# Two adaptive-norm attention layers followed by a gated feed-forward block

A Trainium2 kernel in raw Bass, and a series of changes to it. Each change is traced through the code, then its result is given.

The kernel issues separate instruction streams to Sync, Pool, Scalar, Vector and Tensor, and orders them by semaphores alone. After a setup phase that computes the modulation vectors, each compute engine runs a first loop over `B = 4` samples holding two attention layers, whose residual results go to `x1` and then `x2`. A second loop over the samples does the last layer norm, the two feed-forward matmuls with a GELU between them, and the final gated sum. All matmul results share the eight banks of `ps`, so the counts guard banks as well as data. Inside Vector, `seq` and `step` raise a counter and wait on it where one instruction reads what the one before wrote.

## The inputs

The reference program's inputs, by name, type and shape:

~~~text
x: float32 [4, 256, 256]
cond_2048: float32 [4, 256]
mask_1x1xSxS_ff0: float32 [1, 1, 256, 256]
L0_cond_W_ada: float32 [512, 256]
L0_cond_b_ada: float32 [512]
L0_cond_Wq: float32 [256, 256]
L0_cond_Wkd: float32 [64, 256]
L0_cond_Wku: float32 [64, 64]
L0_cond_Wvu: float32 [64, 64]
L0_cond_Wo: float32 [256, 256]
L1_cond_Wqkv: float32 [768, 256]
L1_cond_q_bias: float32 [256]
L1_cond_v_bias: float32 [256]
L1_cond_scale_mul_log: float32 [1, 16, 1, 1]
L1_cond_Wproj: float32 [256, 256]
L1_cond_bproj: float32 [256]
L1_cond_Wada: float32 [1536, 256]
L1_cond_bada: float32 [1536]
L1_cond_Wfc1: float32 [1024, 256]
L1_cond_bfc1: float32 [1024]
L1_cond_Wfc2: float32 [256, 1024]
L1_cond_bfc2: float32 [256]
~~~

## The kernel

This version passes the check below.

~~~python
import concourse.bass as bass
from concourse import mybir
from contextlib import ExitStack
B, T, C = 4, 256, 256
P = 128
NT, NC = T // P, C // P
H, D, HKV = 16, 16, 4
GROUP = 4
NG = H // GROUP
HID = 4 * C
NF = HID // P
SLOT = 64
STACK = 3 * D
KVW = HKV * D
QK0 = C + KVW
W0 = C + 2 * KVW
NEG = -1e30
LOWEST = -3e38
LN0_EPS, LN1_EPS = 1e-5, 1e-6
ADA0, ADA1 = 4, 8
NADA = ADA0 + ADA1
SB = 0
TB = 2
OB = 6
MB = 7
S_USES = (3, 4)
FILLS = (5, 8)
def build(nc, x, condT, w_adaT, w_ada1T, b_adaT, b_gamma, wqT, wkd, wkuvT, woT, wqkvT, q_bias, v_bias,
          scale_log, wprojT, bproj, wfc1T, bfc1T, wfc2T, bfc2, bias_q, bias_k, ident_d, rope_d, hide_q_d,
          hide_k_d, sel_d, out):
    f32, f32r, bf16 = mybir.dt.float32, mybir.dt.float32r, mybir.dt.bfloat16
    ALU, ACT, AX = mybir.AluOpType, mybir.ActivationFunctionType, mybir.AxisListType
    ctx = ExitStack()
    with ctx:
        def sb(name, shape, dt=f32):
            return ctx.enter_context(nc.sbuf_tensor(name, shape, dt))
        def sem(name):
            return ctx.enter_context(nc.semaphore(name))
        condT_sb = sb("condT_sb", [P, NC, B])
        w_ada_sb = sb("w_ada_sb", [P, NC, 2 * C])
        w_ada1_sb = sb("w_ada1_sb", [P, NC, 6 * C])
        b_ada_sb = sb("b_ada_sb", [P, NADA])
        b_gamma_sb = sb("b_gamma_sb", [P, 2 * C])
        w0_sb = sb("w0_sb", [P, NC, W0])
        wkd_sb = sb("wkd_sb", [64, C])
        wkuv_sb = sb("wkuv_sb", [64, 2 * KVW])
        wo_sb = sb("wo_sb", [P, NC, C])
        wqkv_sb = sb("wqkv_sb", [P, NC, 3 * C])
        wproj_sb = sb("wproj_sb", [P, NC, C])
        wfc1_sb = sb("wfc1_sb", [P, NC, HID])
        wfc2_sb = sb("wfc2_sb", [P, NF, C])
        bfc1_sb = sb("bfc1_sb", [P, NF])
        qv_bias_sb = sb("qv_bias_sb", [P, 2, C])
        out_bias_sb = sb("out_bias_sb", [P, 2, C])
        scale_sb = sb("scale_sb", [P, H])
        ident = sb("ident", [P, P])
        ident_b = sb("ident_b", [P, P], bf16)
        ident_r = sb("ident_r", [P, P], f32r)
        rope = sb("rope", [P, NT, 2, D])
        hide_f = sb("hide_f", [P, 2, 384])
        hide_q = sb("hide_q", [P, 384], bf16)
        hide_k = sb("hide_k", [P, 384], bf16)
        sel_f = sb("sel_f", [2 * GROUP, GROUP, P])
        sel = sb("sel", [2 * GROUP, GROUP, P], f32r)
        bias_f = sb("bias_f", [P, 2, NT, T])
        bias_hi = sb("bias_hi", [P, 2, NT, T], f32r)
        bias_lo = sb("bias_lo", [P, 2, NT, T], f32r)
        silu_e = sb("silu_e", [P, NC, B])
        silu_d = sb("silu_d", [P, NC, B])
        silu_r = sb("silu_r", [P, NC, B])
        siluT = sb("siluT", [P, NC, B])
        silu_b = sb("silu_b", [P, NC, B, P])
        adaT = sb("adaT", [P, NADA, B])
        gamma = sb("gamma", [P, B, 2, C])
        sm_l = sb("sm_l", [P, H])
        sm = sb("sm", [P, H])
        x_in = sb("x_in", [P, NT, C])
        x1 = sb("x1", [P, NT, C])
        x1b = sb("x1b", [P, NT, C])
        bg = sb("bg", [P, C])
        x2 = sb("x2", [P, B, NT, C])
        ada_now = sb("ada_now", [P, NADA])
        stats = sb("stats", [P, NT, 6])
        mv = sb("mv", [P, NT, 2])
        wait_here = sb("wait_here", [P, 1])
        var_eps = sb("var_eps", [P, NT])
        rstd = sb("rstd", [P, NT])
        minus_half = sb("minus_half", [P, 2 * H])
        xn = sb("xn", [P, NT, C])
        hT = sb("hT", [P, NC, T])
        qk = sb("qk", [P, NT, 2 * C])
        qk_a = sb("qk_a", [P, NT, 2 * C])
        qk_b = sb("qk_b", [P, NT, 2 * C])
        ss = sb("ss", [P, NT, 2 * H])
        ss_min = sb("ss_min", [P, NT, 2 * H])
        rs = sb("rs", [P, NT, 2 * H])
        stack1 = sb("stack1", [P, NT, 2 * H, SLOT])
        stack = [stack1[:, :, 0:H + HKV, :], stack1[:]]
        qkT1 = sb("qkT1", [P, H, T], f32r)
        qkT = [qkT1[:, 0:(H + HKV) // 2, :], qkT1[:]]
        vaug = [sb("vaug0", [P, NT, HKV, 2 * D]), sb("vaug1", [P, NT, H, 2 * D])]
        negmax = sb("negmax", [P, H, NT])
        m_parts = sb("m_parts", [P, NG, NT, GROUP, 2])
        mT = sb("mT", [2 * GROUP, 2, 3 * P], f32r)
        prob = sb("prob", [P, 2, GROUP, 2 * T])
        oT_raw = sb("oT_raw", [P, T])
        den = sb("den", [P, NT, GROUP])
        o = sb("o", [P, NT, C])
        oT = sb("oT", [P, NC, T])
        scaled = sb("scaled", [P, NT, C])
        gT = prob[:].rearrange("p a h q -> p (a h q)")[:, 0:NF * T].rearrange("p (f q) -> p f q", f=NF)
        x2b = sb("x2b", [P, NT, C])
        y = sb("y", [P, 2, NT, C])
        ps = ctx.enter_context(nc.psum_tensor("ps", [P, 8, 512], f32))
        cond_in, consts_in, late_in = sem("cond_in"), sem("consts_in"), sem("late_in")
        mlp_in = sem("mlp_in")
        silu_exp, silu_ready, sm_ready = sem("silu_exp"), sem("silu_ready"), sem("sm_ready")
        dve_setup, sm_min = sem("dve_setup"), sem("sm_min")
        setup_mm, setup_dve, pads_set = sem("setup_mm"), sem("setup_dve"), sem("pads_set")
        x_loaded = sem("x_loaded")
        def two(name):
            return [sem(name + "0"), sem(name + "1")]
        dve_seq, pool_seq = sem("dve_seq"), sem("pool_seq")
        xn_ready, xnT_done, hT_ready = two("xn_ready"), two("xnT_done"), two("hT_ready")
        proj_in_done, raw_ready, stack_ready = two("proj_in_done"), sem("raw_ready"), two("stack_ready")
        k1_ready, q1_ready = sem("k1_ready"), sem("q1_ready")
        squares_ready, ss_ready, rs_ready = sem("squares_ready"), sem("ss_ready"), sem("rs_ready")
        var_ready, rstd_ready = two("var_ready"), two("rstd_ready")
        var2_ready, rstd2_ready = sem("var2_ready"), sem("rstd2_ready")
        fill_done, fill_act, fill_dve = two("fill_done"), two("fill_act"), two("fill_dve")
        s_done, max_done, m_ready = two("s_done"), two("max_done"), two("m_ready")
        mT_done, mT_ready, st_done, exp_done = two("mT_done"), two("mT_ready"), two("st_done"), two("exp_done")
        av_done, oT_evac, otr_done, o_ready = two("av_done"), two("oT_evac"), two("otr_done"), two("o_ready")
        oc_done, oc_ready, proj_done, x_ready = two("oc_done"), two("oc_ready"), two("proj_done"), two("x_ready")
        x1b_ready, scaled_ready = sem("x1b_ready"), sem("scaled_ready")
        ln2_seq, xn2_ready, xn2T_done, h2T_ready = sem("ln2_seq"), sem("xn2_ready"), sem("xn2T_done"), sem("h2T_ready")
        fc1_done, gelu_done, fc2_done, y_ready = sem("fc1_done"), sem("gelu_done"), sem("fc2_done"), sem("y_ready")
        x2b_ready, y_stored = sem("x2b_ready"), sem("y_stored")
        DVE_SEQ = 43
        SETUP_MM = 10
        COND_IN, CONSTS_IN, LATE_IN, MLP_IN = 5 * 16, 11 * 16, 11 * 16, 4 * 16
        block = ctx.enter_context(nc.Block())
        x_v = x.rearrange("b (t p) c -> b p t c", p=P)
        out_v = out.rearrange("b (t p) c -> b p t c", p=P)
        def wide(w):
            return w.rearrange("(k p) n -> p k n", p=P)
        def rows(v):
            return v.partition_broadcast(P)
        @block.sync
        def _(sp):
            sp.dma_start(condT_sb[:], condT.rearrange("(k p) b -> p k b", p=P)).then_inc(cond_in, 16)
            sp.dma_start(x_in[:], x_v[0]).then_inc(x_loaded, 16)
            sp.dma_start(ident[:], ident_d).then_inc(consts_in, 16)
            sp.dma_start(w_ada_sb[:], wide(w_adaT)).then_inc(cond_in, 16)
            sp.dma_start(w_ada1_sb[:], wide(w_ada1T)).then_inc(cond_in, 16)
            sp.dma_start(b_ada_sb[:], b_adaT).then_inc(cond_in, 16)
            sp.dma_start(b_gamma_sb[:], rows(b_gamma)).then_inc(cond_in, 16)
            sp.dma_start(wkd_sb[:], wkd).then_inc(consts_in, 16)
            sp.dma_start(wkuv_sb[:], wkuvT).then_inc(consts_in, 16)
            sp.dma_start(w0_sb[:, :, 0:C], wide(wqT)).then_inc(consts_in, 16)
            sp.dma_start(rope[:], rope_d.rearrange("(t p) a d -> p t a d", p=P)).then_inc(consts_in, 16)
            sp.dma_start(hide_f[:, 0, :], hide_q_d).then_inc(consts_in, 16)
            sp.dma_start(hide_f[:, 1, :], hide_k_d).then_inc(consts_in, 16)
            sp.dma_start(sel_f[:], sel_d).then_inc(consts_in, 16)
            sp.dma_start(wo_sb[:], wide(woT)).then_inc(consts_in, 16)
            sp.dma_start(bias_f[:, 0], bias_q.rearrange("(t p) k -> p t k", p=P)).then_inc(consts_in, 16)
            sp.dma_start(bias_f[:, 1], bias_k.rearrange("(t p) k -> p t k", p=P)).then_inc(consts_in, 16)
            with sp.Fori(1, B) as i:
                sp.wait_ge(x_ready[0], i * NT)
                sp.dma_start(x_in[:], x_v[i]).then_inc(x_loaded, 16)
            with sp.Fori(0, B) as i:
                sp.wait_ge(y_ready, i * NT + NT)
                sp.dma_start(out_v[i], y[:, 0]).then_inc(y_stored, 16)
            sp.wait_ge(y_stored, B * 16)
        @block.gpsimd
        def _(pool):
            pool.memset(stack1[:, :, :, STACK:SLOT], 0.0).then_inc(pads_set, 1)
            for v in vaug:
                pool.memset(v[:, :, :, D:2 * D], 1.0).then_inc(pads_set, 1)
            pool.memset(minus_half[:], -0.5).then_inc(pads_set, 1)
            pool.wait_ge(pads_set, 4)
            def inverse_root(i, ready, done):
                pool.wait_ge(ready, i + 1)
                pool.tensor_tensor(rstd[:], var_eps[:], minus_half[:, 0:NT], ALU.pow).then_inc(done, 1)
            with pool.Fori(0, B) as i:
                inverse_root(i, var_ready[0], rstd_ready[0])
                inverse_root(i, var_ready[1], rstd_ready[1])
                pool.wait_ge(x_ready[0], i * NT + NT)
                pool.tensor_tensor(bg[:], out_bias_sb[:, 0], gamma[:, i, 0, :], ALU.mult).then_inc(pool_seq, 1)
                pool.wait_ge(pool_seq, i + 1)
                pool.tensor_tensor(x1b[:], x1[:], bg[:].unsqueeze(1).to_broadcast([P, NT, C]),
                                   ALU.add).then_inc(x1b_ready, 1)
                for t in range(NT):
                    pool.wait_ge(ss_ready, i * NT + t + 1)
                    pool.tensor_tensor(rs[:, t, :], ss_min[:, t, :], minus_half[:], ALU.pow).then_inc(rs_ready, 1)
            with pool.Fori(0, B) as i:
                inverse_root(i, var2_ready, rstd2_ready)
                pool.wait_ge(y_ready, i * NT)
                pool.wait_ge(x_ready[1], i * NT + NT)
                pool.tensor_tensor(bg[:], out_bias_sb[:, 1], gamma[:, i, 1, :], ALU.mult).then_inc(pool_seq, 1)
                pool.wait_ge(pool_seq, B + i + 1)
                pool.tensor_tensor(x2b[:], x2[:, i], bg[:].unsqueeze(1).to_broadcast([P, NT, C]),
                                   ALU.add).then_inc(x2b_ready, 1)
        @block.scalar
        def _(act):
            act.dma_start(scale_sb[:], rows(scale_log)).then_inc(late_in, 16)
            act.dma_start(wqkv_sb[:, 0, :], wqkvT[0:P, :]).then_inc(late_in, 16)
            act.dma_start(wqkv_sb[:, 1, :], wqkvT[P:C, :]).then_inc(late_in, 16)
            act.dma_start(qv_bias_sb[:, 0], rows(q_bias)).then_inc(late_in, 16)
            act.dma_start(qv_bias_sb[:, 1], rows(v_bias)).then_inc(late_in, 16)
            act.dma_start(out_bias_sb[:, 0], rows(bproj)).then_inc(late_in, 16)
            act.dma_start(out_bias_sb[:, 1], rows(bfc2)).then_inc(late_in, 16)
            act.dma_start(wproj_sb[:], wide(wprojT)).then_inc(late_in, 16)
            act.dma_start(bfc1_sb[:], bfc1T).then_inc(late_in, 16)
            act.dma_start(wfc1_sb[:], wide(wfc1T)).then_inc(late_in, 16)
            act.dma_start(wfc2_sb[:], wide(wfc2T)).then_inc(late_in, 16)
            act.wait_ge(cond_in, COND_IN)
            nc.scalar.activation(silu_e[:], condT_sb[:], ACT.Exp, scale=-1.0).then_inc(silu_exp, 1)
            act.wait_ge(sm_min, 1)
            nc.scalar.activation(sm[:], sm_l[:], ACT.Exp).then_inc(sm_ready, 1)
            def attention(i, L):
                act.wait_ge(xnT_done[L], i + 1)
                for c in range(NC):
                    scale, shift = (c, 2 + c) if L == 0 else (ADA0 + c, ADA0 + 4 + c)
                    nc.scalar.activation(hT[:, c, :], ps[:, MB, c * T:(c + 1) * T], ACT.Identity,
                                         bias=ada_now[:, shift:shift + 1],
                                         scale=ada_now[:, scale:scale + 1]).then_inc(hT_ready[L], 1)
                for t in range(NT):
                    act.wait_ge(proj_in_done[L], i * NT + t + 1)
                    if L == 0:
                        nc.scalar.activation(vaug[0][:, t, :, 0:D],
                                             ps[:, SB + t, QK0:W0].rearrange("p (g d) -> p g d", d=D), ACT.Copy)
                        nc.scalar.activation(qk[:, t, 0:QK0], ps[:, SB + t, 0:QK0],
                                             ACT.Copy).then_inc(raw_ready, 1)
                    else:
                        nc.scalar.activation(qk[:, t, C:2 * C], ps[:, 2 * t, C:2 * C],
                                             ACT.Copy).then_inc(k1_ready, 1)
                if L == 1:
                    for t in range(NT):
                        act.wait_ge(k1_ready, i * NT + t + 1)
                        act.wait_ge(q1_ready, i * NT + t + 1)
                        nc.scalar.activation(qk_a[:, t, :], qk[:, t, :], ACT.Square).then_inc(squares_ready, 1)
                for n in range(0, FILLS[L], 2):
                    act.wait_ge(fill_done[L], i * FILLS[L] + n + 1)
                    nc.scalar.activation(qkT[L][:, 2 * FILL_ORDER[L][n]:2 * FILL_ORDER[L][n] + 2, :],
                                         ps[:, FILL_BANK[L][n], :], ACT.Copy).then_inc(fill_act[L], 1)
                cols = 3 * P if L == 0 else 2 * T
                for g in range(NG):
                    width = 3 * P if L == 0 else T
                    act.wait_ge(mT_done[L], i * NG + g + 1)
                    nc.scalar.activation(mT[:, g % 2, 0:width], ps[0:2 * GROUP, MB, 0:width],
                                         ACT.Copy).then_inc(mT_ready[L], 1)
                    for p in range(2):
                        n = 2 * g + p
                        if p == 0 and g >= 2:
                            act.wait_ge(av_done[L], i * NG + g - 1)
                        act.wait_ge(st_done[L], i * 2 * NG + n + 1)
                        nc.scalar.activation(prob[:, g % 2, 2 * p:2 * p + 2, 0:cols],
                                             ps[:, TB + 2 * p:TB + 2 * p + 2, 0:cols], ACT.Exp,
                                             scale=D ** -0.5 if L == 0 else 1.0).then_inc(exp_done[L], 1)
                act.wait_ge(oc_done[L], i + 1)
                nc.scalar.activation(oT[:], ps[:, MB, :], ACT.Copy).then_inc(oc_ready[L], 1)
            with act.Fori(0, B) as i:
                attention(i, 0)
                attention(i, 1)
            with act.Fori(0, B) as i:
                act.wait_ge(xn2T_done, i + 1)
                for c in range(NC):
                    nc.scalar.activation(hT[:, c, :], ps[:, MB, c * T:(c + 1) * T], ACT.Identity,
                                         bias=ada_now[:, ADA0 + 6 + c:ADA0 + 7 + c],
                                         scale=ada_now[:, ADA0 + 2 + c:ADA0 + 3 + c]).then_inc(h2T_ready, 1)
                for f in range(NF):
                    act.wait_ge(fc1_done, i * NF + f + 1)
                    nc.scalar.activation(gT[:, f, :], ps[:, 2 + f % 4, 0:T], ACT.Gelu_apprx_tanh,
                                         bias=bfc1_sb[:, f:f + 1]).then_inc(gelu_done, 1)
        @block.vector
        def _(dve):
            n = [0]
            def seq(i, ins):
                n[0] += 1
                ins.then_inc(dve_seq, 1)
                dve.wait_ge(dve_seq, i * DVE_SEQ + n[0])
            setup = [0]
            def done(ins):
                setup[0] += 1
                ins.then_inc(dve_setup, 1)
                dve.wait_ge(dve_setup, setup[0])
            dve.wait_ge(silu_exp, 1)
            done(nc.vector.tensor_scalar(silu_d[:], silu_e[:], 1.0, None, ALU.add))
            done(nc.vector.reciprocal(silu_r[:], silu_d[:]))
            done(nc.vector.tensor_tensor(siluT[:], condT_sb[:], silu_r[:], ALU.mult))
            nc.vector.tensor_copy(silu_b[:], siluT[:].unsqueeze(3).to_broadcast([P, NC, B, P])).then_inc(silu_ready, 1)
            dve.wait_ge(consts_in, CONSTS_IN)
            nc.vector.tensor_copy(ident_b[:], ident[:]).then_inc(setup_dve, 1)
            nc.vector.tensor_copy(ident_r[:], ident[:]).then_inc(setup_dve, 1)
            nc.vector.tensor_copy(hide_q[:], hide_f[:, 0, :]).then_inc(setup_dve, 1)
            nc.vector.tensor_copy(hide_k[:], hide_f[:, 1, :]).then_inc(setup_dve, 1)
            nc.vector.tensor_copy(sel[:], sel_f[:]).then_inc(setup_dve, 1)
            done(nc.vector.tensor_scalar(bias_f[:], bias_f[:], LOWEST, None, ALU.max))
            done(nc.vector.tensor_copy(bias_hi[:], bias_f[:]))
            nc.vector.tensor_tensor(bias_lo[:], bias_f[:], bias_hi[:].bitcast(f32), ALU.subtract).then_inc(setup_dve, 1)
            dve.wait_ge(late_in, LATE_IN)
            nc.vector.tensor_scalar(sm_l[:], scale_sb[:], 4.605170185988092, None, ALU.min).then_inc(sm_min, 1)
            dve.wait_ge(setup_mm, 1)
            done(nc.vector.tensor_tensor(adaT[:], ps[:, 0, 0:NADA * B].rearrange("p (a b) -> p a b", b=B),
                                         b_ada_sb[:].unsqueeze(2).to_broadcast([P, NADA, B]), ALU.add))
            for first, count in ((0, 2), (ADA0, 4)):
                done(nc.vector.tensor_scalar(adaT[:, first:first + count, :], adaT[:, first:first + count, :],
                                             1.0, None, ALU.add))
            dve.wait_ge(setup_mm, 2)
            nc.vector.tensor_copy(w0_sb[:, :, C:W0], ps[:, 1, 0:NC * 2 * KVW].rearrange("p (k n) -> p k n", k=NC))\
                .then_inc(setup_dve, 1)
            for b in range(B):
                dve.wait_ge(setup_mm, 3 + b)
                done(nc.vector.tensor_tensor(gamma[:, b].rearrange("p a c -> p (a c)"), ps[:, 2 + b, :],
                                             b_gamma_sb[:], ALU.add))
            dve.wait_ge(sm_ready, 1)
            dve.wait_ge(pads_set, 3)
            def layernorm(i, src, eps, step, to_pool, from_pool, ready):
                for t in range(NT):
                    last = nc.vector.bn_stats(stats[:, t, :], src(t))
                step(last)
                nc.vector.memset(wait_here[:], 0.0)
                for t in range(NT):
                    last = nc.vector.bn_aggr(mv[:, t, :], stats[:, t, :])
                step(last)
                nc.vector.tensor_scalar(var_eps[:], mv[:, :, 1], eps, None, ALU.add).then_inc(to_pool, 1)
                dve.wait_ge(from_pool, i + 1)
                for t in range(NT):
                    nc.vector.tensor_scalar(xn[:, t, :], src(t), mv[:, t, 0:1], rstd[:, t:t + 1],
                                            ALU.subtract, ALU.mult).then_inc(ready, 1)
            def put_stack(i, L, t, source, dst, hi2, lo_at):
                hi = dst(0)
                seq(i, nc.vector.tensor_copy(hi.bitcast(f32r), source))
                nc.vector.tensor_copy(dst(hi2), hi)
                return nc.vector.tensor_tensor(dst(lo_at), source, hi, ALU.subtract)
            def head_views(L, t, first, count, at):
                return stack[L][:, t, first:first + count, at * D:(at + 1) * D]
            def attention(i, L):
                src = (lambda t: x_in[:, t, :]) if L == 0 else (lambda t: x1[:, t, :])
                layernorm(i, src, LN0_EPS if L == 0 else LN1_EPS, lambda s: seq(i, s), var_ready[L],
                          rstd_ready[L], xn_ready[L])
                if L == 1:
                    for t in range(NT):
                        dve.wait_ge(proj_in_done[1], i * NT + t + 1)
                        nc.vector.tensor_tensor(vaug[1][:, t, :, 0:D],
                                                ps[:, 2 * t + 1, 0:C].rearrange("p (h d) -> p h d", d=D),
                                                qv_bias_sb[:, 1].rearrange("p (h d) -> p h d", d=D), ALU.add)
                        dve.wait_ge(k1_ready, i * NT + t + 1)
                        nc.vector.tensor_tensor(qk[:, t, 0:C], ps[:, 2 * t, 0:C], qv_bias_sb[:, 0],
                                                ALU.add).then_inc(q1_ready, 1)
                for t in range(NT):
                    if L == 0:
                        nh = H + HKV
                        dve.wait_ge(raw_ready, i * NT + t + 1)
                        xv = qk[:, t, 0:QK0].rearrange("p (h d) -> p h d", d=D)
                        av = qk_a[:, t, 0:QK0].rearrange("p (h d) -> p h d", d=D)
                        bv = qk_b[:, t, 0:QK0].rearrange("p (h d) -> p h d", d=D)
                        cos = rope[:, t, 0, :].unsqueeze(1).to_broadcast([P, nh, D])
                        nc.vector.tensor_tensor(av, xv, cos, ALU.mult)
                        for lo, hi in ((0, D // 2), (D // 2, 0)):
                            sin = rope[:, t, 1, lo:lo + D // 2].unsqueeze(1).to_broadcast([P, nh, D // 2])
                            last = nc.vector.tensor_tensor(bv[:, :, lo:lo + D // 2], xv[:, :, hi:hi + D // 2], sin,
                                                           ALU.mult)
                        seq(i, last)
                        seq(i, nc.vector.tensor_tensor(av, av, bv, ALU.add))
                        for a in range(2):
                            src_q = qk_a[:, t, 0:C].rearrange("p (g a r d) -> p g a r d", a=2, r=4, d=D)[:, :, a]
                            dst_q = stack[0][:, t, 0:H, :].rearrange("p (g r a) s -> p g r a s", a=2, r=4)[:, :, :, a, :]
                            seq(i, nc.vector.tensor_copy(dst_q[:, :, :, 0:D].bitcast(f32r), src_q))
                            nc.vector.tensor_copy(dst_q[:, :, :, 2 * D:3 * D], dst_q[:, :, :, 0:D])
                            nc.vector.tensor_tensor(dst_q[:, :, :, D:2 * D], src_q, dst_q[:, :, :, 0:D], ALU.subtract)
                        src_k = qk_a[:, t, C:QK0].rearrange("p (h d) -> p h d", d=D)
                        k_at = (0, H, HKV)
                    else:
                        dve.wait_ge(squares_ready, i * NT + t + 1)
                        seq(i, nc.vector.tensor_reduce(ss[:, t, :], qk_a[:, t, :].rearrange("p (h d) -> p h d", d=D),
                                                       AX.X, ALU.add))
                        nc.vector.tensor_scalar(ss_min[:, t, :], ss[:, t, :], 1e-24, None, ALU.max)\
                            .then_inc(ss_ready, 1)
                        dve.wait_ge(rs_ready, i * NT + t + 1)
                        seq(i, nc.vector.tensor_tensor(rs[:, t, 0:H], rs[:, t, 0:H], sm[:], ALU.mult))
                        seq(i, nc.vector.tensor_tensor(
                            qk_b[:, t, :].rearrange("p (h d) -> p h d", d=D),
                            qk[:, t, :].rearrange("p (h d) -> p h d", d=D),
                            rs[:, t, :].unsqueeze(2).to_broadcast([P, 2 * H, D]), ALU.mult))
                        src_q = qk_b[:, t, 0:C].rearrange("p (h d) -> p h d", d=D)
                        put_stack(i, 1, t, src_q, lambda at: head_views(1, t, 0, H, at), 2, 1)
                        src_k = qk_b[:, t, C:2 * C].rearrange("p (h d) -> p h d", d=D)
                        k_at = (1, H, H)
                    put_stack(i, L, t, src_k, lambda at: head_views(L, t, k_at[1], k_at[2], at), 1, 2)\
                        .then_inc(stack_ready[L], 1)
                for m in range(1, FILLS[L], 2):
                    dve.wait_ge(fill_done[L], i * FILLS[L] + m + 1)
                    nc.vector.tensor_copy(qkT[L][:, 2 * FILL_ORDER[L][m]:2 * FILL_ORDER[L][m] + 2, :],
                                          ps[:, FILL_BANK[L][m], :].rearrange("p (j t) -> p j t", j=2))\
                        .then_inc(fill_dve[L], 1)
                def maxima(g):
                    for u in range(S_USES[L]):
                        s = S_USES[L] * g + u
                        dve.wait_ge(s_done[L], i * S_USES[L] * NG + s + 1)
                        if L == 0 and u == 0:
                            heads, t, nh = GROUP * g, 0, GROUP
                        elif L == 0:
                            heads, t, nh = GROUP * g + 2 * (u - 1), 1, 2
                        else:
                            heads, t, nh = GROUP * g + 2 * (u // 2), u % 2, 2
                        nc.vector.tensor_reduce(negmax[:, heads:heads + nh, t],
                                                ps[:, SB + s % 2, :].rearrange("p (h k) -> p h k", h=nh),
                                                AX.X, ALU.max, negate=True).then_inc(max_done[L], 1)
                    dve.wait_ge(max_done[L], i * S_USES[L] * NG + S_USES[L] * (g + 1))
                    nm = negmax[:, GROUP * g:GROUP * (g + 1), :].rearrange("p h t -> p t h")
                    seq(i, nc.vector.tensor_copy(m_parts[:, g, :, :, 0].bitcast(f32r), nm))
                    nc.vector.tensor_tensor(m_parts[:, g, :, :, 1], nm, m_parts[:, g, :, :, 0],
                                            ALU.subtract).then_inc(m_ready[L], 1)
                def divide(g):
                    dve.wait_ge(otr_done[L], i * NG + g + 1)
                    ov = ps[:, MB, 0:2 * P].rearrange("p (t h s) -> p t h s", t=NT, h=GROUP)
                    seq(i, nc.vector.reciprocal(den[:], ov[:, :, :, D]))
                    for t in range(NT):
                        og = o[:, t, g * GROUP * D:(g + 1) * GROUP * D]
                        ogv, ovv = og.rearrange("p (h d) -> p h d", d=D), ov[:, t, :, 0:D]
                        dv = den[:, t, :].unsqueeze(2).to_broadcast([P, GROUP, D])
                        if L == 1:
                            ogv = og.rearrange("p (b a d) -> p a b d", a=2, d=D)
                            ovv = ovv.rearrange("p (a b) d -> p a b d", a=2)
                            dv = den[:, t, :].rearrange("p (a b) -> p a b", a=2).unsqueeze(3)\
                                .to_broadcast([P, 2, 2, D])
                        last = nc.vector.tensor_tensor(ogv, ovv, dv, ALU.mult)
                    last.then_inc(o_ready[L], 1)
                def evacuate(g):
                    dve.wait_ge(av_done[L], i * NG + g + 1)
                    nc.vector.tensor_copy(oT_raw[:], ps[:, OB, 0:T]).then_inc(oT_evac[L], 1)
                maxima(0)
                for g in range(NG):
                    if g + 1 < NG:
                        maxima(g + 1)
                    if g >= 2:
                        divide(g - 2)
                    if g >= 1:
                        evacuate(g - 1)
                divide(NG - 2)
                evacuate(NG - 1)
                divide(NG - 1)
            with dve.Fori(0, B) as i:
                n[0] = 0
                dve.wait_ge(x_loaded, i * 16 + 16)
                seq(i, nc.vector.tensor_copy(ada_now[:], adaT[:, :, i]))
                attention(i, 0)
                for t in range(NT):
                    dve.wait_ge(proj_done[0], i * NT + t + 1)
                    nc.vector.tensor_tensor(x1[:, t, :], x_in[:, t, :], ps[:, SB + t, 0:C],
                                            ALU.add).then_inc(x_ready[0], 1)
                dve.wait_ge(x_ready[0], i * NT + NT)
                attention(i, 1)
                dve.wait_ge(x1b_ready, i + 1)
                for t in range(NT):
                    dve.wait_ge(proj_done[1], i * NT + t + 1)
                    seq(i, nc.vector.tensor_tensor(scaled[:, t, :], ps[:, SB + t, 0:C], gamma[:, i, 0, :], ALU.mult))
                    nc.vector.tensor_tensor(x2[:, i, t, :], scaled[:, t, :], x1b[:, t, :],
                                            ALU.add).then_inc(x_ready[1], 1)
                assert n[0] == DVE_SEQ, n[0]
            LN2 = 2 + NT + 1
            with dve.Fori(0, B) as i:
                m = [0]
                def step(ins):
                    m[0] += 1
                    ins.then_inc(ln2_seq, 1)
                    dve.wait_ge(ln2_seq, i * LN2 + m[0])
                dve.wait_ge(x_ready[1], B * NT)
                step(nc.vector.tensor_copy(ada_now[:], adaT[:, :, i]))
                layernorm(i, lambda t: x2[:, i, t, :], LN1_EPS, step, var2_ready, rstd2_ready, xn2_ready)
                dve.wait_ge(x2b_ready, i + 1)
                for t in range(NT):
                    dve.wait_ge(fc2_done, i * NT + t + 1)
                    if t == 0:
                        dve.wait_ge(y_stored, i * 16)
                    step(nc.vector.tensor_tensor(scaled[:, t, :], ps[:, SB + t, 0:C], gamma[:, i, 1, :], ALU.mult))
                    nc.vector.tensor_tensor(y[:, 0, t, :], scaled[:, t, :], x2b[:, t, :],
                                            ALU.add).then_inc(y_ready, 1)
                assert m[0] == LN2, m[0]
        @block.tensor
        def _(pe):
            mm, tr = nc.tensor.matmul, nc.tensor.transpose
            pe.wait_ge(cond_in, COND_IN)
            pe.wait_ge(silu_ready, 1)
            for a in range(NADA):
                for k in range(NC):
                    if a < ADA0:
                        w, rhs = w_ada_sb[:, k, a * P:(a + 1) * P], condT_sb[:, k, :]
                    else:
                        col = 2 * C + (a - ADA0) * P
                        w, rhs = w_ada1_sb[:, k, col:col + P], siluT[:, k, :]
                    last = mm(ps[:, 0, a * B:(a + 1) * B], w, rhs, start=k == 0, stop=k == NC - 1)
            last.then_inc(setup_mm, 1)
            pe.wait_ge(consts_in, CONSTS_IN)
            for k in range(NC):
                last = mm(ps[:, 1, k * 2 * KVW:(k + 1) * 2 * KVW], wkd_sb[:, k * P:(k + 1) * P], wkuv_sb[:],
                          start=True, stop=True)
            last.then_inc(setup_mm, 1)
            for b in range(B):
                for k in range(NC):
                    last = mm(ps[:, 2 + b, :], silu_b[:, k, b, :], w_ada1_sb[:, k, 0:2 * C],
                              start=k == 0, stop=k == NC - 1)
                last.then_inc(setup_mm, 1)
            pe.wait_ge(setup_dve, 7)
            pe.wait_ge(late_in, LATE_IN)
            pe.wait_ge(dve_setup, 12)
            def transposed_norm(i, ready, count):
                for t in range(NT):
                    pe.wait_ge(ready, i * NT + t + 1)
                    for c in range(NC):
                        last = tr(ps[:, MB, c * T + t * P:c * T + (t + 1) * P], xn[:, t, c * P:(c + 1) * P], ident[:])
                last.then_inc(count, 1)
            def scores(i, L, g):
                for u in range(S_USES[L]):
                    s = S_USES[L] * g + u
                    if s >= 2:
                        pe.wait_ge(max_done[L], i * S_USES[L] * NG + s - 1)
                    bank = ps[:, SB + s % 2, :]
                    if L == 0 and u == 0:
                        t, heads, keys = 0, range(GROUP * g, GROUP * g + GROUP), P
                    elif L == 0:
                        t, keys = 1, T
                        heads = range(GROUP * g + 2 * (u - 1), GROUP * g + 2 * u)
                    else:
                        t, keys = u % 2, T
                        heads = range(GROUP * g + 2 * (u // 2), GROUP * g + 2 * (u // 2) + 2)
                    nh = len(heads)
                    if L == 0:
                        hide = hide_q[:, 0:P] if t == 0 else hide_q[:, P:3 * P]
                        mm(bank, ident_b[:], hide.unsqueeze(1).to_broadcast([P, nh, keys]), start=True, stop=False)
                    else:
                        for j, part in enumerate((bias_hi, bias_lo)):
                            mm(bank, ident_r[:], part[:, 0, t, :].unsqueeze(1).to_broadcast([P, nh, keys]),
                               start=j == 0, stop=False)
                    for j, h in enumerate(heads):
                        qb, kb, half = place(L, h)
                        last = mm(bank[:, j * keys:(j + 1) * keys],
                                  qkT[L][half:half + STACK, qb, t * P:(t + 1) * P],
                                  qkT[L][half:half + STACK, kb, 0:keys], start=False, stop=j == nh - 1)
                    last.then_inc(s_done[L], 1)
            def place(L, h):
                h = head_at(L, h)
                if L == 0:
                    return (h // 8) * 4 + h % 4, H // 2 + h // 8, SLOT * ((h // 4) % 2)
                return h // 2, H // 2 + h // 2, SLOT * (h % 2)
            def transposed_maxima(i, L, g):
                pe.wait_ge(m_ready[L], i * NG + g + 1)
                if g >= 3:
                    pe.wait_ge(o_ready[L], i * NG + g - 2)
                for at, t in enumerate((0, 1, 1) if L == 0 else (0, 1)):
                    last = tr(ps[0:2 * GROUP, MB, at * P:(at + 1) * P],
                              m_parts[:, g, t].rearrange("p h a -> p (h a)"), ident[:])
                last.then_inc(mT_done[L], 1)
            def scores_T(i, L, g):
                pe.wait_ge(mT_ready[L], i * NG + g + 1)
                for p in range(2):
                    n = 2 * g + p
                    if n >= 2:
                        pe.wait_ge(exp_done[L], i * 2 * NG + n - 1)
                    for j in range(2):
                        h = GROUP * g + 2 * p + j
                        qb, kb, half = place(L, h)
                        bank = ps[:, TB + 2 * p + j, :]
                        if L == 0:
                            mm(bank[:, 0:3 * P], ident_b[:], hide_k[:], start=True, stop=False)
                            mm(bank[:, 0:3 * P], sel[:, 2 * p + j, :], mT[:, g % 2, :], start=False, stop=False)
                            spans = ((0, 0, 0, T), (1, T, P, T))
                        else:
                            for a, part in enumerate((bias_hi, bias_lo)):
                                mm(bank, ident_r[:], part[:, 1].rearrange("p t q -> p (t q)"),
                                   start=a == 0, stop=False)
                            mm(bank, sel[:, 2 * p + j, :], mT[:, g % 2, 0:T].unsqueeze(1).to_broadcast([2 * GROUP, 2, T]),
                               start=False, stop=False)
                            spans = ((0, 0, 0, T), (1, T, 0, T))
                        for kt, col, q0, q1 in spans:
                            last = mm(bank[:, col:col + q1 - q0], qkT[L][half:half + STACK, kb, kt * P:(kt + 1) * P],
                                      qkT[L][half:half + STACK, qb, q0:q1], start=False, stop=kt == 1)
                    last.then_inc(st_done[L], 1)
            def outputs(i, L, g):
                pe.wait_ge(exp_done[L], i * 2 * NG + 2 * g + 2)
                if g >= 1:
                    pe.wait_ge(oT_evac[L], i * NG + g)
                for kt in range(2):
                    q0 = P if L == 0 and kt == 1 else 0
                    for j in range(GROUP):
                        vh = g if L == 0 else head_at(L, GROUP * g + j)
                        last = mm(ps[2 * D * j:2 * D * (j + 1), OB, q0:T], vaug[L][:, kt, vh, :],
                                  prob[:, g % 2, j, kt * T:kt * T + T - q0], start=kt == 0, stop=kt == 1)
                last.then_inc(av_done[L], 1)
            def transposed_outputs(i, L, g):
                pe.wait_ge(oT_evac[L], i * NG + g + 1)
                pe.wait_ge(mT_ready[L], i * NG + min(g + 3, NG))
                if g >= 1:
                    pe.wait_ge(o_ready[L], i * NG + g)
                for t in range(NT):
                    last = tr(ps[:, MB, t * P:(t + 1) * P], oT_raw[:, t * P:(t + 1) * P], ident[:])
                last.then_inc(otr_done[L], 1)
            def attention(i, L):
                transposed_norm(i, xn_ready[L], xnT_done[L])
                pe.wait_ge(hT_ready[L], i * NC + NC)
                w = w0_sb if L == 0 else wqkv_sb
                for t in range(NT):
                    spans = ((SB + t, 0, W0),) if L == 0 else ((2 * t, 0, 2 * C), (2 * t + 1, 2 * C, 3 * C))
                    for bank, n0, n1 in spans:
                        for c in range(NC):
                            last = mm(ps[:, bank, 0:n1 - n0], hT[:, c, t * P:(t + 1) * P], w[:, c, n0:n1],
                                      start=c == 0, stop=c == NC - 1)
                    last.then_inc(proj_in_done[L], 1)
                pe.wait_ge(stack_ready[L], i * NT + NT)
                for n in range(FILLS[L]):
                    for j in range(2):
                        blk = 2 * FILL_ORDER[L][n] + j
                        for t in range(NT):
                            last = tr(ps[:, FILL_BANK[L][n], j * T + t * P:j * T + (t + 1) * P],
                                      stack[L][:, t, 2 * blk:2 * blk + 2, :].rearrange("p h s -> p (h s)"), ident[:])
                    last.then_inc(fill_done[L], 1)
                pe.wait_ge(fill_act[L], (i + 1) * ((FILLS[L] + 1) // 2))
                pe.wait_ge(fill_dve[L], (i + 1) * (FILLS[L] // 2))
                scores(i, L, 0)
                for g in range(NG):
                    if g + 1 < NG:
                        scores(i, L, g + 1)
                    transposed_maxima(i, L, g)
                    if g >= 2:
                        transposed_outputs(i, L, g - 2)
                    scores_T(i, L, g)
                    if g >= 1:
                        outputs(i, L, g - 1)
                transposed_outputs(i, L, NG - 2)
                outputs(i, L, NG - 1)
                transposed_outputs(i, L, NG - 1)
                pe.wait_ge(o_ready[L], i * NG + NG)
                for c in range(NC):
                    for t in range(NT):
                        last = tr(ps[:, MB, c * T + t * P:c * T + (t + 1) * P], o[:, t, c * P:(c + 1) * P], ident[:])
                last.then_inc(oc_done[L], 1)
                pe.wait_ge(oc_ready[L], i + 1)
                w = wo_sb if L == 0 else wproj_sb
                for t in range(NT):
                    for c in range(NC):
                        last = mm(ps[:, SB + t, 0:C], oT[:, c, t * P:(t + 1) * P], w[:, c, :],
                                  start=c == 0, stop=c == NC - 1)
                    last.then_inc(proj_done[L], 1)
            with pe.Fori(0, B) as i:
                attention(i, 0)
                attention(i, 1)
            with pe.Fori(0, B) as i:
                transposed_norm(i, xn2_ready, xn2T_done)
                pe.wait_ge(h2T_ready, i * NC + NC)
                for f in range(NF):
                    if f >= 4:
                        pe.wait_ge(gelu_done, i * NF + f - 3)
                    for c in range(NC):
                        last = mm(ps[:, 2 + f % 4, 0:T], wfc1_sb[:, c, f * P:(f + 1) * P], hT[:, c, :],
                                  start=c == 0, stop=c == NC - 1)
                    last.then_inc(fc1_done, 1)
                for t in range(NT):
                    for f in range(NF):
                        if t == 0:
                            pe.wait_ge(gelu_done, i * NF + f + 1)
                        last = mm(ps[:, SB + t, 0:C], gT[:, f, t * P:(t + 1) * P], wfc2_sb[:, f, :],
                                  start=f == 0, stop=f == NF - 1)
                    last.then_inc(fc2_done, 1)
def head_at(L, n):
    return n if L == 0 else n // GROUP * GROUP + (0, 2, 1, 3)[n % GROUP]
FILL_ORDER = ((4, 0, 1, 2, 3), (0, 4, 1, 5, 2, 6, 3, 7))
FILL_BANK = ((2, 3, 4, 5, 6), (0, 1, 2, 3, 4, 5, 6, 7))
def kernel(x, cond_2048, mask_1x1xSxS_ff0, L0_cond_W_ada, L0_cond_b_ada, L0_cond_Wq, L0_cond_Wkd, L0_cond_Wku,
           L0_cond_Wvu, L0_cond_Wo, L1_cond_Wqkv, L1_cond_q_bias, L1_cond_v_bias, L1_cond_scale_mul_log,
           L1_cond_Wproj, L1_cond_bproj, L1_cond_Wada, L1_cond_bada, L1_cond_Wfc1, L1_cond_bfc1, L1_cond_Wfc2,
           L1_cond_bfc2):
    import numpy as np
    import concourse.bacc as bacc
    from concourse.bass_utils import run_bass_kernel_spmd
    def arr(a):
        return np.ascontiguousarray(np.asarray(a))
    pos = np.arange(T)
    freqs = (1.0 / np.float32(10000.0) ** (np.arange(0, D, 2, dtype=np.float32) / D)).astype(np.float32)
    angle = pos.astype(np.float32)[:, None] * freqs[None, :]
    rope = np.zeros((T, 2, D), np.float32)
    rope[:, 0, :] = np.concatenate([np.cos(angle), np.cos(angle)], -1)
    rope[:, 1, :] = np.concatenate([-np.sin(angle), np.sin(angle)], -1)
    blk = pos // 128
    hidden = ((np.abs(pos[None, :] - pos[:, None]) > 32) & ~(pos % 64 == 0)[None, :]) | (blk[None, :] > blk[:, None])
    hide = np.where(hidden, np.float32(NEG), np.float32(0.0)).astype(np.float32)
    hide_q = np.concatenate([hide[0:P, 0:P], hide[P:T, :]], 1)
    hide_k = np.concatenate([hide.T[0:P, :], hide.T[P:T, P:T]], 1)
    sel = np.zeros((2 * GROUP, GROUP, P), np.float32)
    for j in range(GROUP):
        sel[2 * j:2 * j + 2, j, :] = 1.0
    bada, wada = arr(L1_cond_bada), arr(L1_cond_Wada)
    mask = arr(mask_1x1xSxS_ff0).reshape(T, T)
    arrays = {
        "x": arr(x),
        "condT": arr(arr(cond_2048).T),
        "w_adaT": arr(arr(L0_cond_W_ada).T),
        "w_ada1T": arr(wada.T),
        "b_adaT": arr(np.concatenate([arr(L0_cond_b_ada), bada[2 * C:]]).reshape(NADA, P).T),
        "b_gamma": bada[0:2 * C],
        "wqT": arr(arr(L0_cond_Wq).T),
        "wkd": arr(L0_cond_Wkd),
        "wkuvT": arr(np.concatenate([arr(L0_cond_Wku), arr(L0_cond_Wvu)], 0).T),
        "woT": arr(arr(L0_cond_Wo).T),
        "wqkvT": arr(arr(L1_cond_Wqkv).T),
        "q_bias": arr(L1_cond_q_bias),
        "v_bias": arr(L1_cond_v_bias),
        "scale_log": arr(L1_cond_scale_mul_log).reshape(H),
        "wprojT": arr(arr(L1_cond_Wproj).T),
        "bproj": arr(L1_cond_bproj),
        "wfc1T": arr(arr(L1_cond_Wfc1).T),
        "bfc1T": arr(arr(L1_cond_bfc1).reshape(NF, P).T),
        "wfc2T": arr(arr(L1_cond_Wfc2).T),
        "bfc2": arr(L1_cond_bfc2),
        "bias_q": mask,
        "bias_k": arr(mask.T),
        "ident_d": np.eye(P, dtype=np.float32),
        "rope_d": rope,
        "hide_q_d": arr(hide_q),
        "hide_k_d": arr(hide_k),
        "sel_d": sel,
    }
    nc = bacc.Bacc("TRN2", target_bir_lowering=False, num_devices=1)
    aps = {n: nc.dram_tensor("in_" + n, a.shape, mybir.dt.from_np(a.dtype), kind="ExternalInput").ap()
           for n, a in arrays.items()}
    out = nc.dram_tensor("out_0", (B, T, C), mybir.dt.float32, kind="ExternalOutput").ap()
    build(nc, out=out, **aps)
    r = run_bass_kernel_spmd(nc, [{"in_" + n: a for n, a in arrays.items()}], core_ids=[0])
    return r.results[0]["out_0"]
~~~

## The check

Each version is built for the chip and then run in the instruction-level simulator with its race detector on. The run must end, and the outputs must be finite and agree with the reference within bounds. A version can fail by a data race (a PSUM bank conflict among them), a semaphore race, a deadlock, NaN or inf, wrong values, a read of memory that it has not written, or a refusal by the build. The simulator fills memory that was never written with NaN and refuses most reads of bytes that still belong to an earlier tile.

## Change 1, to the kernel above

~~~diff
--- before.py
+++ after.py
@@ -195,8 +195,6 @@
                     pool.tensor_tensor(rs[:, t, :], ss_min[:, t, :], minus_half[:], ALU.pow).then_inc(rs_ready, 1)
             with pool.Fori(0, B) as i:
                 inverse_root(i, var2_ready, rstd2_ready)
-                pool.wait_ge(y_ready, i * NT)
-                pool.wait_ge(x_ready[1], i * NT + NT)
                 pool.tensor_tensor(bg[:], out_bias_sb[:, 1], gamma[:, i, 1, :], ALU.mult).then_inc(pool_seq, 1)
                 pool.wait_ge(pool_seq, B + i + 1)
                 pool.tensor_tensor(x2b[:], x2[:, i], bg[:].unsqueeze(1).to_broadcast([P, NT, C]),
~~~

The change removes Pool's waits on `y_ready` and `x_ready[1]` from its second loop, leaving `inverse_root`'s wait on `var2_ready` ahead of the writes of `bg` and `x2b`. Two things are to be checked: whether Vector's adds that read `x2b` in one pass are finished before Pool rewrites `x2b` in the next, and whether `x2[:, i]` is completely written before Pool's add reads it.

`x2b` is read by Vector's two adds that raise `y_ready`, at the end of a pass. Pool rewrites it in pass `i` after `inverse_root` has waited for `var2_ready` to reach `i + 1`. That count rises once per pass, by the `tensor_scalar` that writes `var_eps`. Between the adds of pass `i - 1` and that instruction stand the `ada_now` copy, the `bn_stats` and the `bn_aggr`, with three `step` waits. The Trainium skill, "PSUM — Partial Sum Buffer", calls Vector's queue strict FIFO, so the adds are finished first. Before those adds Vector had also waited for `x2b_ready` at `i`, so Pool's previous read of `bg` is over as well; for pass 0 the wait on `x1b_ready` in Vector's first loop does the same.

`x2[:, i]` is written in Vector's first loop by adds that raise `x_ready[1]`, `NT = 2` per sample and 8 in all. Every second-loop pass on Vector begins with `dve.wait_ge(x_ready[1], B * NT)`, a wait for all 8. `var2_ready` rises behind it, so Pool's add finds every slice complete.

Verdict: it passes the check.

Result: the version passed the check.

## Change 2, on top of change 1

~~~diff
--- before.py
+++ after.py
@@ -170,7 +170,7 @@
                 sp.dma_start(x_in[:], x_v[i]).then_inc(x_loaded, 16)
             with sp.Fori(0, B) as i:
                 sp.wait_ge(y_ready, i * NT + NT)
-                sp.dma_start(out_v[i], y[:, 0]).then_inc(y_stored, 16)
+                sp.dma_start(out_v[i], x2[:, i]).then_inc(y_stored, 16)
             sp.wait_ge(y_stored, B * 16)
         @block.gpsimd
         def _(pool):
@@ -471,10 +471,8 @@
                 dve.wait_ge(x2b_ready, i + 1)
                 for t in range(NT):
                     dve.wait_ge(fc2_done, i * NT + t + 1)
-                    if t == 0:
-                        dve.wait_ge(y_stored, i * 16)
                     step(nc.vector.tensor_tensor(scaled[:, t, :], ps[:, SB + t, 0:C], gamma[:, i, 1, :], ALU.mult))
-                    nc.vector.tensor_tensor(y[:, 0, t, :], scaled[:, t, :], x2b[:, t, :],
+                    nc.vector.tensor_tensor(x2[:, i, t, :], scaled[:, t, :], x2b[:, t, :],
                                             ALU.add).then_inc(y_ready, 1)
                 assert m[0] == LN2, m[0]
         @block.tensor
~~~

The change writes the final sum into `x2[:, i, t, :]` in place of `y`, stores the output from `x2[:, i]`, and drops Vector's wait on `y_stored`. Two things are to be checked: whether every read of `x2[:, i]` by `layernorm` and by Pool's `x2b` add is finished before the sum overwrites it, and whether nothing writes `x2[:, i]` again once its store may have begun.

In pass `i`, `layernorm` reads `x2[:, i]` in `bn_stats`, closed by `step(last)`, and again in the two instructions that write `xn` and raise `xn2_ready`. Tensor transposes each `xn` tile only after its `xn2_ready` count, and both feed-forward matmul stages follow, so `fc2_done` for this pass comes after those reads. The third reader is Pool's add into `x2b`, which raises `x2b_ready`. Vector passes `dve.wait_ge(x2b_ready, i + 1)` and the wait on `fc2_done` before each sum, so all the readers are done when the slice is overwritten.

The two sums of pass `i` raise `y_ready` to `2 * i + 2`, and Sync starts the store at `i * NT + NT`, the same number. `x2` has one slice for each of the four samples, and later passes read and write other slices. The first loop's writes ended before `x_ready[1]` reached 8, where Vector's second loop begins. No write can follow into a slice being stored, so Vector needs no `y_stored` count, and Sync's closing wait for `B * 16` covers all four stores.

Verdict: it passes the check.

Result: the version passed the check.

## Change 3, on top of change 2

~~~diff
--- before.py
+++ after.py
@@ -110,7 +110,6 @@
         scaled = sb("scaled", [P, NT, C])
         gT = prob[:].rearrange("p a h q -> p (a h q)")[:, 0:NF * T].rearrange("p (f q) -> p f q", f=NF)
         x2b = sb("x2b", [P, NT, C])
-        y = sb("y", [P, 2, NT, C])
         ps = ctx.enter_context(nc.psum_tensor("ps", [P, 8, 512], f32))
         cond_in, consts_in, late_in = sem("cond_in"), sem("consts_in"), sem("late_in")
         mlp_in = sem("mlp_in")
@@ -318,7 +317,6 @@
                 for t in range(NT):
                     last = nc.vector.bn_stats(stats[:, t, :], src(t))
                 step(last)
-                nc.vector.memset(wait_here[:], 0.0)
                 for t in range(NT):
                     last = nc.vector.bn_aggr(mv[:, t, :], stats[:, t, :])
                 step(last)
~~~

The change deletes the buffer `y` and removes the `memset` of `wait_here` that stood in `layernorm` between the wait made by `step(last)` and the `bn_aggr` loop. Two things are to be checked: whether every `bn_aggr` reads `stats` only after the `bn_stats` that wrote it has finished, and whether no remaining instruction uses `y` or depends on `wait_here` being written.

The two `bn_stats` write `stats[:, 0, :]` and `stats[:, 1, :]`, and `step(last)` hangs an increment on the second and then waits for it on Vector. In the first loop `step` is `seq` on `dve_seq`; in the second it counts `ln2_seq`. Vector's queue is FIFO, so the first `bn_stats` precedes the one that is waited for. The Trainium skill, "VectorE: DVE Perf Modes", says a semaphore between two Vector operations removes the stale read of a result just written. That wait stands directly ahead of the `bn_aggr` loop, so both slices have been written when they are read.

The `memset` went through neither `seq` nor `step`, so the totals stay at `DVE_SEQ = 43` and `LN2 = 5`, and every wait computed from them keeps its number. `wait_here` was only ever written by it, and no instruction reads it. In the version the diff starts from, the sum goes to `x2[:, i, t, :]` and the store reads `x2[:, i]`; `y_ready` and `y_stored` are semaphores, so nothing names the buffer `y`.

Verdict: it passes the check.

Result: the version passed the check.

## Change 4, to the kernel above

~~~diff
--- before.py
+++ after.py
@@ -122,8 +122,7 @@
             return [sem(name + "0"), sem(name + "1")]
         dve_seq, pool_seq = sem("dve_seq"), sem("pool_seq")
         xn_ready, xnT_done, hT_ready = two("xn_ready"), two("xnT_done"), two("hT_ready")
-        proj_in_done, raw_ready, stack_ready = two("proj_in_done"), sem("raw_ready"), two("stack_ready")
-        k1_ready, q1_ready = sem("k1_ready"), sem("q1_ready")
+        proj_in_done, raw_ready, stack_ready = two("proj_in_done"), two("raw_ready"), two("stack_ready")
         squares_ready, ss_ready, rs_ready = sem("squares_ready"), sem("ss_ready"), sem("rs_ready")
         var_ready, rstd_ready = two("var_ready"), two("rstd_ready")
         var2_ready, rstd2_ready = sem("var2_ready"), sem("rstd2_ready")
@@ -231,14 +230,13 @@
                         nc.scalar.activation(vaug[0][:, t, :, 0:D],
                                              ps[:, SB + t, QK0:W0].rearrange("p (g d) -> p g d", d=D), ACT.Copy)
                         nc.scalar.activation(qk[:, t, 0:QK0], ps[:, SB + t, 0:QK0],
-                                             ACT.Copy).then_inc(raw_ready, 1)
+                                             ACT.Copy).then_inc(raw_ready[0], 1)
                     else:
                         nc.scalar.activation(qk[:, t, C:2 * C], ps[:, 2 * t, C:2 * C],
-                                             ACT.Copy).then_inc(k1_ready, 1)
+                                             ACT.Copy).then_inc(raw_ready[1], 1)
                 if L == 1:
                     for t in range(NT):
-                        act.wait_ge(k1_ready, i * NT + t + 1)
-                        act.wait_ge(q1_ready, i * NT + t + 1)
+                        act.wait_ge(raw_ready[1], i * 2 * NT + NT + t + 1)
                         nc.scalar.activation(qk_a[:, t, :], qk[:, t, :], ACT.Square).then_inc(squares_ready, 1)
                 for n in range(0, FILLS[L], 2):
                     act.wait_ge(fill_done[L], i * FILLS[L] + n + 1)
@@ -346,13 +344,13 @@
                         nc.vector.tensor_tensor(vaug[1][:, t, :, 0:D],
                                                 ps[:, 2 * t + 1, 0:C].rearrange("p (h d) -> p h d", d=D),
                                                 qv_bias_sb[:, 1].rearrange("p (h d) -> p h d", d=D), ALU.add)
-                        dve.wait_ge(k1_ready, i * NT + t + 1)
+                        dve.wait_ge(raw_ready[1], i * 2 * NT + t + 1)
                         nc.vector.tensor_tensor(qk[:, t, 0:C], ps[:, 2 * t, 0:C], qv_bias_sb[:, 0],
-                                                ALU.add).then_inc(q1_ready, 1)
+                                                ALU.add).then_inc(raw_ready[1], 1)
                 for t in range(NT):
                     if L == 0:
                         nh = H + HKV
-                        dve.wait_ge(raw_ready, i * NT + t + 1)
+                        dve.wait_ge(raw_ready[0], i * NT + t + 1)
                         xv = qk[:, t, 0:QK0].rearrange("p (h d) -> p h d", d=D)
                         av = qk_a[:, t, 0:QK0].rearrange("p (h d) -> p h d", d=D)
                         bv = qk_b[:, t, 0:QK0].rearrange("p (h d) -> p h d", d=D)
@@ -418,15 +416,9 @@
                     ov = ps[:, MB, 0:2 * P].rearrange("p (t h s) -> p t h s", t=NT, h=GROUP)
                     seq(i, nc.vector.reciprocal(den[:], ov[:, :, :, D]))
                     for t in range(NT):
-                        og = o[:, t, g * GROUP * D:(g + 1) * GROUP * D]
-                        ogv, ovv = og.rearrange("p (h d) -> p h d", d=D), ov[:, t, :, 0:D]
-                        dv = den[:, t, :].unsqueeze(2).to_broadcast([P, GROUP, D])
-                        if L == 1:
-                            ogv = og.rearrange("p (b a d) -> p a b d", a=2, d=D)
-                            ovv = ovv.rearrange("p (a b) d -> p a b d", a=2)
-                            dv = den[:, t, :].rearrange("p (a b) -> p a b", a=2).unsqueeze(3)\
-                                .to_broadcast([P, 2, 2, D])
-                        last = nc.vector.tensor_tensor(ogv, ovv, dv, ALU.mult)
+                        last = nc.vector.tensor_tensor(
+                            o[:, t, g * GROUP * D:(g + 1) * GROUP * D].rearrange("p (h d) -> p h d", d=D),
+                            ov[:, t, :, 0:D], den[:, t, :].unsqueeze(2).to_broadcast([P, GROUP, D]), ALU.mult)
                     last.then_inc(o_ready[L], 1)
                 def evacuate(g):
                     dve.wait_ge(av_done[L], i * NG + g + 1)
@@ -541,7 +533,6 @@
                                   qkT[L][half:half + STACK, kb, 0:keys], start=False, stop=j == nh - 1)
                     last.then_inc(s_done[L], 1)
             def place(L, h):
-                h = head_at(L, h)
                 if L == 0:
                     return (h // 8) * 4 + h % 4, H // 2 + h // 8, SLOT * ((h // 4) % 2)
                 return h // 2, H // 2 + h // 2, SLOT * (h % 2)
@@ -585,7 +576,7 @@
                 for kt in range(2):
                     q0 = P if L == 0 and kt == 1 else 0
                     for j in range(GROUP):
-                        vh = g if L == 0 else head_at(L, GROUP * g + j)
+                        vh = g if L == 0 else GROUP * g + j
                         last = mm(ps[2 * D * j:2 * D * (j + 1), OB, q0:T], vaug[L][:, kt, vh, :],
                                   prob[:, g % 2, j, kt * T:kt * T + T - q0], start=kt == 0, stop=kt == 1)
                 last.then_inc(av_done[L], 1)
@@ -663,8 +654,6 @@
                         last = mm(ps[:, SB + t, 0:C], gT[:, f, t * P:(t + 1) * P], wfc2_sb[:, f, :],
                                   start=f == 0, stop=f == NF - 1)
                     last.then_inc(fc2_done, 1)
-def head_at(L, n):
-    return n if L == 0 else n // GROUP * GROUP + (0, 2, 1, 3)[n % GROUP]
 FILL_ORDER = ((4, 0, 1, 2, 3), (0, 4, 1, 5, 2, 6, 3, 7))
 FILL_BANK = ((2, 3, 4, 5, 6), (0, 1, 2, 3, 4, 5, 6, 7))
 def kernel(x, cond_2048, mask_1x1xSxS_ff0, L0_cond_W_ada, L0_cond_b_ada, L0_cond_Wq, L0_cond_Wkd, L0_cond_Wku,
~~~

The change replaces `k1_ready` and `q1_ready` with one semaphore, `raw_ready[1]`, incremented by both engines, and removes the `head_at` permutation of the second layer's heads. Two things are to be checked: whether each wait on `raw_ready[1]` is met only after the particular writes and bank reads it stands for, and whether the heads sharing a bank in `scores` may use the `qkT` halves `place` now gives them.

Each pass raises `raw_ready[1]` four times: twice by Scalar's copies of `ps[:, 2 * t, C:2 * C]`, twice by Vector's adds into `qk[:, t, 0:C]`. In pass 0 Vector waits for 1 and then 2. Only Scalar's copy for `t = 0` can give 1. Vector's own add for `t = 0` then gives 2, with Scalar's copy for `t = 1` still pending, though the wait stands for that copy. `proj_in_done[1]` at 2 has released both engines, so both may read bank 2 together. The Trainium skill, "PSUM — Partial Sum Buffer", counts that as a collision even on disjoint columns. For the data that each `Square` reads, Scalar's waits for 3 and 4 suffice, since any three increments include both for `t = 0`.

In `scores`, `place` now gives heads 0 and 1 the `qkT` halves at partitions 0 and 64, and both write one bank with no wait between. Different row tiles of one tiling mode may not write one bank and quadrant with neither a wait nor an explicit drain between, so this is a second fault. It comes later: Tensor first waits on `stack_ready[1]`, which Vector raises only after the wait for 2.

Verdict: it fails with a semaphore race.

Result: the version failed with a semaphore race.

~~~text
SemaphoreRace: DVE (I-706) waits for semaphore $124 raw_ready1 >= 2, which can be met by DVE (I-700) (incremented it to 2) and also by Activation (I-291) (incremented it to 3): on hardware the wait may pass after either.
~~~

## Change 5, on top of change 2

~~~diff
--- before.py
+++ after.py
@@ -110,7 +110,6 @@
         scaled = sb("scaled", [P, NT, C])
         gT = prob[:].rearrange("p a h q -> p (a h q)")[:, 0:NF * T].rearrange("p (f q) -> p f q", f=NF)
         x2b = sb("x2b", [P, NT, C])
-        y = sb("y", [P, 2, NT, C])
         ps = ctx.enter_context(nc.psum_tensor("ps", [P, 8, 512], f32))
         cond_in, consts_in, late_in = sem("cond_in"), sem("consts_in"), sem("late_in")
         mlp_in = sem("mlp_in")
@@ -195,6 +194,8 @@
                     pool.tensor_tensor(rs[:, t, :], ss_min[:, t, :], minus_half[:], ALU.pow).then_inc(rs_ready, 1)
             with pool.Fori(0, B) as i:
                 inverse_root(i, var2_ready, rstd2_ready)
+                pool.wait_ge(y_ready, i * NT)
+                pool.wait_ge(x_ready[1], i * NT + NT)
                 pool.tensor_tensor(bg[:], out_bias_sb[:, 1], gamma[:, i, 1, :], ALU.mult).then_inc(pool_seq, 1)
                 pool.wait_ge(pool_seq, B + i + 1)
                 pool.tensor_tensor(x2b[:], x2[:, i], bg[:].unsqueeze(1).to_broadcast([P, NT, C]),
~~~

The change deletes the buffer `y` and puts waits on `y_ready` and `x_ready[1]` back before Pool's writes of `bg` and `x2b` in its second loop. Two things are to be checked: whether both counts are reached in every pass without needing the `x2b_ready` increment that Pool has yet to make, and whether no remaining instruction names `y`, with the sum and store both using `x2[:, i]`.

In pass `i` Pool's first restored wait asks `y_ready` for `i * NT`, which is 0, 2, 4, 6 over the four passes. Those increments come from Vector's sums in passes before `i`, which needed `x2b_ready` only up to `i`, already raised by Pool's pass `i - 1`. The second asks `x_ready[1]` for at most `3 * 2 + 2 = 8`, and Vector's first loop makes all 8 with counts that Pool raises in its own first loop, `x1b_ready` among them. Both waits stand after `inverse_root`, so Pool has issued what raises `rstd2_ready` before it stops. The two waits therefore close no cycle with Vector's waits on `rstd2_ready` and `x2b_ready`.

`y` was the last SBUF buffer allocated. The sum now writes `x2[:, i, t, :]` and Sync's store reads `x2[:, i]`, while `y_ready` and `y_stored` are only semaphores, so no instruction names the buffer. Vector overwrites the slice after `x2b_ready` reaches `i + 1`, which ends Pool's read of it, and the store starts when `y_ready` reaches `i * NT + NT`, after both sums.

Verdict: it passes the check.

Result: the version passed the check.
